# A change to a kernel

A Trainium2 kernel in raw Bass. Each change is traced through the code before it is run; then its result is given, and at the end why.

## The inputs

From the reference program:

~~~python
kernel_name = 'mk_decoder_preln_d1_seqx_r8_0a7ec4'
~~~

The reference program's inputs, by name, type and shape:

~~~text
x: float32 [8, 256, 256]
ctx_2048: float32 [8, 64, 256]
mask_1xSxS2_ff0: float32 [1, 256, 64]
L0_attn_W_in: float32 [8512, 256]
L0_attn_conv_w: float32 [4352, 1, 4]
L0_attn_conv_b: float32 [4352]
L0_attn_dt_bias: float32 [64]
L0_attn_A_log: float32 [64]
L0_attn_D_param: float32 [64]
L0_attn_norm_w: float32 [4096]
L0_attn_W_out: float32 [256, 4096]
L0_xattn_Wq: float32 [256, 2048]
L0_xattn_bq: float32 [2048]
L0_xattn_Wk: float32 [256, 512]
L0_xattn_bk: float32 [512]
L0_xattn_Wv: float32 [256, 512]
L0_xattn_bv: float32 [512]
L0_xattn_Wo: float32 [2048, 256]
L0_xattn_qn_w: float32 [128]
L0_xattn_kn_w: float32 [128]
L0_ffn_w_router: float32 [8, 256]
L0_ffn_wg: float32 [8, 640, 256]
L0_ffn_wu: float32 [8, 640, 256]
L0_ffn_wd: float32 [8, 256, 640]
L0_ffn_sg: float32 [2, 640, 256]
L0_ffn_su: float32 [2, 640, 256]
L0_ffn_sd: float32 [2, 256, 640]
~~~

## The kernel

This version passes the check below. Parts that the changes do not touch are left out, as marked.

~~~python
from contextlib import ExitStack
import concourse.bass as bass
from concourse import mybir
F32 = mybir.dt.float32
F32R = mybir.dt.float32r
I32 = mybir.dt.int32
U32 = mybir.dt.uint32
ALU = mybir.AluOpType
ACT = mybir.ActivationFunctionType
AX_X = mybir.AxisListType.X
P = 128
HID = 256
# ... lines 13 to 17 left out
TPG = TG // P
# ... lines 19 to 23 left out
        dve.bn_stats(st[:, n, :], x_of(t)).then_inc(ln_stats, 1)
    dve.wait_ge(ln_stats, stats_before + len(tiles))
    for n, t in enumerate(tiles):
        last = dve.bn_aggr(mv[:, n, :], st[:, n, :])
    last.then_inc(ln_aggr, 1)
LOG1P = (0.999999995286271, -0.4999990240751432, 0.3332996201155487, -0.24954129513611, 0.19675918024936162,
         -0.15305531407386763, 0.10603551345611961, -0.05695851244285219, 0.01985091841566344, -0.0032439045008046856)
def rank_steps(dve, then, score, earlier, above, tied, first, both):
    shape = [P, score.shape[1], score.shape[2], score.shape[2]]
    mine = score.unsqueeze(3).broadcast_to(shape)
    other = score.unsqueeze(2).broadcast_to(shape)
    then(dve.tensor_tensor(above, other, mine, ALU.is_gt))
    then(dve.tensor_tensor(tied, other, mine, ALU.is_equal))
    then(dve.tensor_tensor(tied, tied, earlier.unsqueeze(1).broadcast_to(shape), ALU.mult))
    then(dve.tensor_tensor(above, above, tied, ALU.add))
    then(dve.tensor_reduce(both, above, AX_X, ALU.add))
    then(dve.tensor_scalar(first[:, 0], both, 0.5, None, ALU.is_lt))
    then(dve.tensor_scalar(both, both, 1.5, None, ALU.is_lt))
    return dve.tensor_tensor(first[:, 1], both, first[:, 0], ALU.subtract)
def mamba_phase(nc, xres, ident, raw, banks, scratch, tiny, xT, next_loads, keys, split, x, w_xz, w_bc, w_dt, conv_w, conv_b, dt_bias, a_log, d_param, norm_w,
                w_out):
    xT_hi, xT_lo = xT
    ctx_T, wk, ctx_loaded, k_ready = keys
    wq_raw, wq_loaded, wq_copied, wq_split = split
    NCT = w_xz.shape[1]
    HD = 64
    HPT = P // HD
    NH = NCT * HPT
    CB = 2
    SEQ = 256
    BG = TG // SEQ
    TAPS = conv_w.shape[-1]
    CONV = TAPS - 1
    EPS = 1e-5
    N = NG * NCT
    XZ = 2 * KK * P
# ... lines 60 to 66 stand in the diff
        def sb(name, shape, dt=F32):
            return ctx.enter_context(nc.sbuf_tensor("m_" + name, shape, dt))
        def sem(name):
            s = ctx.enter_context(nc.semaphore("m_" + name))
            numbers.append(s.num)
            return s
        a_dram = nc.dram_tensor("a_by_head", [NG, NH, TG], F32, kind="Internal").ap()
        w_dram = nc.dram_tensor("w_split", [NCT, P, 4 * KK * P], F32, kind="Internal").ap()
        neg_half = tiny[:, 0:NT]
        d_ch = tiny[:, NT:NT + NCT]
        cb = tiny[:, NT + NCT:NT + NCT + conv_b.shape[1]]
        cw = sb("cw", [P, conv_w.shape[1], TAPS])
        won = sb("won", [P, NCT, HID])
        ones = sb("ones", [P, 1])
        cb_diag = sb("cb_diag", [P, 2 * BG, 2 * P])
        cb_off = sb("cb_off", [P, 2 * BG, P])
        dt = sb("dt", [P, 2 * TPG, NH])
        cum = sb("cum", [P, 2 * TPG, NH])
        wbc_hi = sb("wbc_hi", [P, KK, CB * P], F32R)
        wbc_lo = sb("wbc_lo", [P, KK, CB * P], F32R)
        wdt_hl = sb("wdt_hl", [P, KK, 2, NH], F32R)
        fold = sb("fold", [P, NH])
        dtb = sb("dtb", [P, NH])
        neg_a = sb("neg_a", [P, NH])
        nw = sb("nw", [P, NCT])
        upto = sb("upto", [P, P])
        neg_after = sb("neg_after", [P, P])
        mask = sb("mask", [P, 2 * P])
        st = sb("st", [P, NT, 6])
        mv = sb("mv", [P, NT, 2])
        rstd = sb("rstd", [P, NT])
        wxz = [sb(f"wxz{u}", [P, 2, 2, KK, P], F32R)[:] for u in range(3)]
        a_all = [sb(f"a_all{u}", [P, HPT, TG])[:] for u in range(3)]
        mat = sb("mat", [P, 3, 3 * HPT * BG * P])
        xc = sb("xc", [P, 2, TG])
        xs = sb("xs", [P, 2, TG])
        zs = sb("zs", [P, 2, TG])
        xdt = sb("xdt", [P, TPG, P])
        gy = sb("gy", [P, 2, TG])
        gT = sb("gT", [P, 2, TG])
        g_sq = sb("g_sq", [P, 2, TG])
        g_sum = sb("g_sum", [P, 2, TG])
        r_out = sb("r_out", [P, TPG])
        w_raw = raw[:, 0:RING * XZ].rearrange("p (r m) -> p r m", r=RING)
        late = raw[:, RING * XZ:]
        wbc = late[:, 0:KK * CB * P].rearrange("p (k c) -> p k c", k=KK)
        bxc = late[:, 0:CB * TG].rearrange("p (i t) -> p i t", i=CB)
        dtT = late[:, CB * TG:(CB + 1) * TG]
        aT = late[:, (CB + 1) * TG:(CB + 1) * TG + SEQ]
        t_u = late[:, (CB + 1) * TG + SEQ:(CB + 2) * TG].rearrange("p (t h) -> p t h", t=TPG)
        flat = scratch.rearrange("p t c -> p (t c)")
        bcT = flat[:, 0:CB * TG].rearrange("p (i t) -> p i t", i=CB)
        xn = flat[:, CB * TG:3 * CB * TG].rearrange("p (n c) -> p n c", n=EARLY)
        bps = flat[:, 2 * CB * TG:3 * CB * TG].rearrange("p (i t) -> p i t", i=CB)
        thz = flat[:, 6 * TG:7 * TG]
        t_z = flat[:, 7 * TG:7 * TG + SEQ].rearrange("p (t h) -> p t h", t=TPG)
        wdt = flat[:, 7 * TG + SEQ:7 * TG + SEQ + KK * NH].rearrange("p (k h) -> p k h", k=KK)
        def pb(name, banks=1):
            return ctx.enter_context(nc.psum_tensor("m_" + name, [P, banks * TG], F32))
        shared = [banks[:, b * TG:(b + 1) * TG] for b in range(4)]
        ps_x, ps_z, ps_t = shared[0:2], shared[2], shared[3]
        ps_y, ps_s = pb("ps_y"), pb("ps_s")
        ps_out = pb("ps_out", 2)
        x_loaded = [sem(f"x_loaded{g}") for g in range(NG)]
        wdt_loaded, wbc_loaded, small_loaded, late_loaded = (
            sem(n) for n in ("wdt_loaded", "wbc_loaded", "small_loaded", "late_loaded"))
        wo_loaded = [sem(f"wo_loaded{i}") for i in range(2)]
        raw_loaded = [sem(f"raw_loaded{u}") for u in range(RING)]
        w_stored = [sem(f"w_stored{u}") for u in range(3)]
        w_hi_act, w_hi_pool, w_lo_done, a_stored = (
# ... lines 137 to 144 stand in the diff
            sem(n) for n in ("dtT_ready", "dtT_done", "dt_ready", "dt_step", "dt_exp", "a_exp", "a_neg", "dA_done"))
        cum_ready, cum_done, aT_ready, aT_done = (
            sem(n) for n in ("cum_ready", "cum_done", "aT_ready", "aT_done"))
        halved, bc_ready, bc_scaled, bc_copied, bc_conv, bc_tanh, bc_done = (
            sem(n) for n in ("halved", "bc_ready", "bc_scaled", "bc_copied", "bc_conv", "bc_tanh", "bc_done"))
        cb_ready, cb_done = sem("cb_ready"), sem("cb_done")
        (x_ready, z_ready, t_ready, y_ready, out_ready, sum_ready) = (
            sem(n) for n in ("x_ready", "z_ready", "t_ready", "y_ready", "out_ready", "sum_ready"))
        (x_scaled, gap_done, exp_done, x_tanh, z_tanh, g_squared) = (
            sem(n) for n in ("x_scaled", "gap_done", "exp_done", "x_tanh", "z_tanh", "g_squared"))
        mat_off = sem("mat_off")
        (conv_step, x_silu, z_silu, xdt_done, mat_done, gy_done, g_done, sum_mean, x_added) = (
            sem(n) for n in ("conv_step", "x_silu", "z_silu", "xdt_done", "mat_done", "gy_done", "g_done",
                             "sum_mean", "x_added"))
        (g_summed, r_veps, r_done) = (sem(n) for n in ("g_summed", "r_veps", "r_done"))
        w_loaded, a_loaded = ([sem(f"{n}{u}") for u in range(3)] for n in ("w_loaded", "a_loaded"))
        def batches(ap):
            return ap.rearrange("p (b t) -> p b t", b=BG)
        def tile_bank(n):
            if n >= EARLY:
                return ps_s[:, n % 2 * HID:(n % 2 + 1) * HID]
            return (ps_out[:, 0:HID], ps_out[:, TG:TG + HID], ps_t[:, 0:HID], ps_x[1][:, 0:HID])[n % 4]
        def tile_whole(n):
            return n + 1 if n < EARLY else n // 2 * 2 + 2
        def bc_bank(h, i):
            if h > 0:
                return ps_s[:, :]
            return (ps_y[:, :], ps_z[:, :])[i]
        def bc_taps(h, i):
            if h > 0:
                return bps[:, i, :]
            return (ps_y[:, :], ps_z[:, :])[i]
        def kept(h):
            return slice(h % 2 * TPG, (h % 2 + 1) * TPG)
        def xn_slot(n):
            return n if n < EARLY else n % TPG
        def diagonal(u):
            return mat[:, u, 0:2 * HPT * BG * P].rearrange("p (h c) -> p h c", h=HPT)
        def beside(u):
            return mat[:, u, 2 * HPT * BG * P:].rearrange("p (h c) -> p h c", h=HPT)
        def first_rows(u, h, b):
            at = (h * BG + b) * 2 * P
            pair = mat[:, u, at:].rearrange("p (j t) -> p j t", t=P)
            step = (2 * HPT * BG * P + (h * BG + b) * P - at) // P
            return pair[:, 0:step + 1:step, :]
        def later_rows(u, h, b):
            at = (h * BG + b) * 2 * P + P
            return mat[:, u, at:at + P]
        block = ctx.enter_context(nc.Block())
        @block.sync
        def _(sp):
            x_t = x.rearrange("b (n p) c -> p (b n) c", p=P)
            def x_load(g):
                ts = slice(g * TPG, (g + 1) * TPG)
                sp.dma_start(xres[:, ts, :], x_t[:, ts, :]).then_inc(x_loaded[g], 16)
# ... lines 200 to 206 stand in the diff
                sp.dma_start(w_dram[c], wxz[c % 3].rearrange("p s w k m -> p (s w k m)").bitcast(F32))\
                    .then_inc(w_stored[c % 3], 16)
                if c + RING < NCT:
                    raw_load(c + RING)
            def w_load(n):
                sp.wait_ge(z_ready, n - 2)
                if n == NCT:
                    for u in range(3):
                        sp.wait_ge(w_stored[u], 16 * ((NCT - u + 2) // 3))
                sp.dma_start(wxz[n % 3].rearrange("p s w k m -> p (s w k m)").bitcast(F32), w_dram[n % NCT])\
                    .then_inc(w_loaded[n % 3], 16)
            def a_store(h):
                sp.wait_ge(aT_done, h + 1)
                for i in range(2):
                    sp.dma_start(a_dram[h].rearrange("h (r i t) -> i h r t", i=2, t=P)[i],
                                 aT[i * NH:(i + 1) * NH, :].rearrange("h (r t) -> h r t", t=P))\
                        .then_inc(a_stored, 16)
            def a_load(n):
                g, c, u = n // NCT, n % NCT, n % 3
                if n >= 3:
                    sp.wait_ge(gap_done, HPT * (n - 2))
                if c == 0:
                    sp.wait_ge(a_stored, 32 * (g + 1))
                row = a_dram[g, c * HPT:(c + 1) * HPT, :].rearrange("h t -> (h t)")
                sp.dma_start(a_all[u].rearrange("p h t -> p (h t)"), row.partition_broadcast(P))\
                    .then_inc(a_loaded[u], 16)
            x_load(0)
            x_load(1)
            sp.dma_start(wdt[:], w_dt).then_inc(wdt_loaded, 16)
            sp.dma_start(wbc[:], w_bc).then_inc(wbc_loaded, 16)
            for dst, src in ((cw[:], conv_w), (cb[:], conv_b), (dtb[:], dt_bias.partition_broadcast(P)),
                             (neg_a[:], a_log.partition_broadcast(P))):
                sp.dma_start(dst, src).then_inc(small_loaded, 16)
            for c in range(RING):
                raw_load(c)
            wo_load(0)
# ... lines 243 to 255 stand in the diff
                if k + 5 < N:
                    a_load(k + 5)
                if AHEAD <= k + 4 < NCT:
                    w_store(k + 4)
                elif NCT <= k + 4 < N:
                    w_load(k + 4)
                if j == 24 and 0 <= g < NG - 1:
                    a_store(g + 1)
                if k == (NG - 1) * NCT + 2:
                    sp.wait_ge(w_lo_done, NCT)
                    sp.wait_ge(a_stored, 32 * NG)
                    sp.wait_ge(cb_done, BG * NG)
                    for dst, src, loaded in next_loads:
                        sp.dma_start(dst, src).then_inc(loaded, 16)
        @block.gpsimd
        def _(pool):
            def consts():
                pool.memset(neg_half[:], -0.5).then_inc(consts_done, 1)
                pool.memset(ones[:], 1.0).then_inc(consts_done, 1)
                pool.memset(upto[:], 1.0).then_inc(consts_done, 1)
                pool.memset(neg_after[:], -1.0).then_inc(consts_done, 1)
                pool.memset(mask[:], 1.0).then_inc(consts_done, 1)
                pool.tensor_tensor(fold[:], ident[:, 0:NH], ident[:, NH:P], ALU.add).then_inc(fold_done, 1)
                pool.wait_ge(consts_done, 5)
                for tri in (upto[:], mask[:, 0:P], mask[:, P:2 * P]):
                    pool.affine_select(out=tri, in_=tri, compare_op=ALU.is_ge, fill=0.0, base=0,
                                       pattern=[[1, P]], channel_multiplier=-1).then_inc(consts_done, 1)
                pool.affine_select(out=neg_after[:], in_=neg_after[:], compare_op=ALU.is_gt, fill=0.0, base=0,
                                   pattern=[[-1, P]], channel_multiplier=1).then_inc(consts_done, 1)
            def ln_root(g):
                ts = slice(g * TPG, (g + 1) * TPG)
                pool.wait_ge(ln_aggr, g + 1)
                pool.tensor_scalar(rstd[:, ts], mv[:, ts, 1], EPS, 0.0, ALU.add, ALU.add).then_inc(ln_veps, 1)
                pool.wait_ge(ln_veps, g + 1)
                pool.tensor_tensor(rstd[:, ts], rstd[:, ts], neg_half[:, ts], ALU.pow).then_inc(ln_rstd, 1)
            def normalise(n):
                pool.wait_ge(ln_rstd, n // TPG + 1)
                pool.wait_ge(xT_ready, n - TPG - (TPG if n < EARLY + TPG else 0) + 1)
                pool.tensor_scalar(xn[:, xn_slot(n), :], xres[:, n, :], mv[:, n, 0:1], rstd[:, n:n + 1],
                                   ALU.subtract, ALU.mult).then_inc(normed_late, 1)
            def small_low():
                pool.wait_ge(small_hi, 2)
                pool.tensor_tensor(wdt_hl[:, :, 1, :], wdt[:], wdt_hl[:, :, 0, :].bitcast(F32), ALU.subtract)\
                    .then_inc(small_lo, 1)
                pool.tensor_tensor(wbc_lo[:], wbc[:], wbc_hi[:].bitcast(F32), ALU.subtract).then_inc(small_lo, 1)
            def part(c, s):
                return wxz[c % 3][:, s].rearrange("p w k m -> p (w k m)")
            def w_high(c):
                pool.wait_ge(raw_loaded[c % RING], 16 * (c // RING + 1))
                pool.wait_ge(z_ready, c - 2)
                pool.wait_ge(w_stored[c % 3], 16 * (c // 3))
                pool.tensor_copy(part(c, 0), w_raw[:, c % RING]).then_inc(w_hi_pool, 1)
            def w_low(c):
                if c < AHEAD:
                    pool.wait_ge(w_hi_act, c + 1)
                else:
# ... lines 312 to 322 stand in the diff
                pool.wait_ge(cb_done, (n // NCT + 1) * BG)
                pool.tensor_tensor(off, off, cb_off[:, g * BG:(g + 1) * BG, :].rearrange("p b t -> p (b t)").unsqueeze(1)
                                   .broadcast_to([P, HPT, BG * P]), ALU.mult).then_inc(mat_off, 1)
            def product(n):
                pool.wait_ge(gy_done, n + 1)
                pool.wait_ge(z_silu, n + 1)
                if n >= 2:
                    pool.wait_ge(out_ready, n - 1)
                    pool.wait_ge(g_squared, n - 1)
                pool.tensor_tensor(gT[:, n % 2, :], gy[:, n % 2, :], zs[:, n % 2, :], ALU.mult).then_inc(g_done, 1)
            def add_square(n):
                g, c = n // NCT, n % NCT
                pool.wait_ge(g_squared, n + 1)
                if c == 0:
                    if g >= 2:
                        pool.wait_ge(sum_ready, g - 1)
                    pool.tensor_copy(g_sum[:, g % 2, :], g_sq[:, n % 2, :]).then_inc(g_summed, 1)
                else:
                    pool.wait_ge(g_summed, n)
                    pool.tensor_tensor(g_sum[:, g % 2, :], g_sum[:, g % 2, :], g_sq[:, n % 2, :], ALU.add)\
                        .then_inc(g_summed, 1)
            def root(g):
                pool.wait_ge(sum_mean, g + 1)
                pool.tensor_scalar(r_out[:], r_out[:], 4 * EPS, 0.0, ALU.add, ALU.add).then_inc(r_veps, 1)
                pool.wait_ge(r_veps, g + 1)
                pool.tensor_tensor(r_out[:], r_out[:], neg_half[:, 0:TPG], ALU.pow).then_inc(r_done, 1)
            consts()
            ln_root(0)
            ln_root(1)
            small_low()
            for c in range(AHEAD):
                w_low(c)
            w_high(AHEAD)
            w_low(AHEAD)
            matrices_off(0)
            for n in range(N):
                g, j = n // NCT, n % NCT
                if j == 1 and n > 1:
                    root(g - 1)
                if n + 1 < N:
                    pool.wait_ge(mat_done, n + 2)
# ... lines 364 to 380 stand in the diff
                    if 7 <= j < 7 + TPG:
                        normalise((g + 2) * TPG + j - 7)
            root(NG - 1)
        @block.scalar
        def _(act):
            def xT_high(n):
                act.wait_ge(xT_ready, tile_whole(n))
                act.activation(xT_hi[:, :, n * P:(n + 1) * P], tile_bank(n).rearrange("p (k t) -> p k t", k=KK),
                               ACT.Copy).then_inc(xT_hi_done, 1)
            def dtT_copy(h):
                act.wait_ge(dtT_ready, h + 1)
                if h >= 1:
                    act.wait_ge(dt_ready, h)
                act.activation(dtT[:], ps_s[:, :], ACT.Copy).then_inc(dtT_done, 1)
            def soft_exp(h):
                act.wait_ge(dt_step, SOFT * h + 2)
                act.activation(t_u[:], t_u[:], ACT.Exp).then_inc(dt_exp, 1)
            def aT_copy(h):
                act.wait_ge(aT_ready, h + 1)
                if h >= 1:
                    act.wait_ge(a_stored, 32 * h)
                act.activation(aT[:], ps_s[:, 0:SEQ], ACT.Copy).then_inc(aT_done, 1)
            def bc_scale(h, i):
                m = h * CB + i
                act.wait_ge(bc_ready, m + 1)
                if h >= 1:
                    act.wait_ge(bc_done, m - CB + 1)
                act.activation(bxc[:, i, :], bc_bank(h, i), ACT.Identity, bias=cb[:, NCT + i:NCT + i + 1],
                               scale=cw[:, NCT + i, TAPS - 1:TAPS]).then_inc(bc_scaled, 1)
            def bc_copy(h, i):
                act.activation(bps[:, i, :], bc_bank(h, i), ACT.Copy).then_inc(bc_copied, 1)
            def bc_tanh_of(h, i):
                act.wait_ge(bc_conv, (h * CB + i + 1) * CONV)
                act.activation(bc_taps(h, i), bxc[:, i, :], ACT.Tanh).then_inc(bc_tanh, 1)
            def w_high(c):
                act.wait_ge(raw_loaded[c % RING], 16)
# ... lines 417 to 423 stand in the diff
                if n >= 2:
                    act.wait_ge(x_silu, n - 1)
                act.activation(xc[:, n % 2, :], ps_x[n % 2][:, :], ACT.Identity, bias=cb[:, c:c + 1],
                               scale=cw[:, c, TAPS - 1:TAPS]).then_inc(x_scaled, 1)
            def gaps(n, h):
                g, c, u = n // NCT, n % NCT, n % 3
                if h == 0:
                    act.wait_ge(a_loaded[u], 16 * (n // 3 + 1))
                    if c == 0:
                        act.wait_ge(cum_done, g + 1)
                    if n >= 3:
                        act.wait_ge(y_ready, n - 2)
                head = c * HPT + h
                for b in range(BG):
                    t = g % 2 * TPG + 2 * b
                    act.activation(first_rows(u, h, b),
                                   a_all[u][:, h, b * SEQ:(b + 1) * SEQ].rearrange("p (j t) -> p j t", t=P),
                                   ACT.Relu, bias=cum[:, t, head:head + 1], scale=-1.0)
                    last = act.activation(later_rows(u, h, b), a_all[u][:, h, b * SEQ + P:(b + 1) * SEQ],
                                          ACT.Relu, bias=cum[:, t + 1, head:head + 1], scale=-1.0)
                last.then_inc(gap_done, 1)
            def decays(n):
                act.wait_ge(gap_done, HPT * (n + 1))
                act.activation(mat[:, n % 3], mat[:, n % 3], ACT.Exp, scale=-1.0).then_inc(exp_done, 1)
            def square(n):
                act.wait_ge(g_done, n + 1)
                if n >= 2:
                    act.wait_ge(g_summed, n - 1)
                act.activation(g_sq[:, n % 2, :], gT[:, n % 2, :], ACT.Square).then_inc(g_squared, 1)
            def tanh_x(n):
                act.wait_ge(conv_step, (n + 1) * CONV)
                act.activation(ps_x[n % 2][:, :], xc[:, n % 2, :], ACT.Tanh).then_inc(x_tanh, 1)
            def tanh_z(n):
                act.wait_ge(z_ready, n + 1)
                if n >= 1:
                    act.wait_ge(z_silu, n)
                act.activation(thz, ps_z[:, :], ACT.Tanh, scale=0.5).then_inc(z_tanh, 1)
            def wq_high():
                act.wait_ge(wq_loaded, 16)
                act.wait_ge(z_ready, N)
                for k in range(KK):
                    act.activation(xT_hi[:, k, :], wq_raw[:, k, :], ACT.Copy).then_inc(wq_copied, 1)
            def prepare_next(n):
                h, j = n // NCT + 1, n % NCT
                if j == 3:
                    bc_scale(h, 0)
                if j == 4:
                    bc_copy(h, 0)
                if j == 6:
                    bc_scale(h, 1)
                if j == 7:
                    bc_copy(h, 1)
                if j == 8:
                    bc_tanh_of(h, 0)
                if j == 9:
                    dtT_copy(h)
                if j == 11:
                    bc_tanh_of(h, 1)
                if j == 13:
                    soft_exp(h)
                if j in (14, 28) and h + 1 < NG:
                    for n in range(2):
                        xT_high((h + 1) * TPG + n + (2 if j == 28 else 0))
                if j == 24:
                    aT_copy(h)
            act.wait_ge(wdt_loaded, 16)
# ... lines 490 to 499 stand in the diff
            act.wait_ge(small_lo, 2)
            bc_scale(0, 0)
            soft_exp(0)
            w_high(1)
            bc_scale(0, 1)
            for n in range(TPG, EARLY):
                xT_high(n)
            w_high(2)
# ... lines 508 to 523 stand in the diff
            tanh_x(0)
            decays(0)
            tanh_z(0)
            scale_x(1)
            gaps(1, 0)
            gaps(1, 1)
            tanh_x(1)
            decays(1)
            tanh_z(1)
# ... lines 533 to 538 stand in the diff
                if n + 2 < N:
                    gaps(n + 2, 0)
                if n + 2 < N:
                    gaps(n + 2, 1)
                if n + 1 < N:
                    tanh_x(n + 1)
                if n == N - 1:
                    wq_high()
                if n >= 1:
                    square(n - 1)
                if n + 1 < N:
                    tanh_z(n + 1)
                if n < N - NCT:
                    prepare_next(n)
                if n + 2 < N:
                    decays(n + 2)
            square(N - 1)
        @block.vector
        def _(dve):
            def tile_stats(n):
                if n % TPG == 0:
                    dve.wait_ge(x_loaded[n // TPG], 16)
                dve.bn_stats(st[:, n, :], xres[:, n, :]).then_inc(ln_stats, 1)
            def tile_aggr(g):
                dve.wait_ge(ln_stats, (g + 1) * TPG)
                for n in range(g * TPG, (g + 1) * TPG):
                    last = dve.bn_aggr(mv[:, n, :], st[:, n, :])
                last.then_inc(ln_aggr, 1)
            def normalise(n):
                dve.wait_ge(ln_rstd, n // TPG + 1)
                dve.tensor_scalar(xn[:, xn_slot(n), :], xres[:, n, :], mv[:, n, 0:1], rstd[:, n:n + 1],
                                  ALU.subtract, ALU.mult).then_inc(normed, 1)
            def xT_low(n):
                dve.wait_ge(xT_hi_done, tile_whole(n))
                ts = slice(n * P, (n + 1) * P)
                dve.tensor_tensor(xT_lo[:, :, ts], tile_bank(n).rearrange("p (k t) -> p k t", k=KK),
# ... lines 575 to 607 left out
            def bc_taps_of(h, i, k):
# ... lines 609 to 611 left out
                elif k == 1:
# ... lines 613 to 641 left out
            def matrices(n):
# ... lines 643 to 646 left out
                dve.tensor_tensor(diag, diag, cb_diag[:, g * BG:(g + 1) * BG, :].rearrange("p b t -> p (b t)").unsqueeze(1)
                                  .broadcast_to([P, HPT, BG * 2 * P]), ALU.mult).then_inc(mat_done, 1)
# ... lines 649 to 658 left out
            def x_times_dt(n):
                g, c = n // NCT, n % NCT
                dve.wait_ge(t_ready, n + 1)
                dve.tensor_tensor(xdt[:].rearrange("p t (h d) -> p t h d", h=HPT),
                                  ps_t[:, :].rearrange("p (t h d) -> p t h d", t=TPG, h=HPT),
                                  dt[:, kept(g), c * HPT:(c + 1) * HPT].unsqueeze(3)
                                  .broadcast_to([P, TPG, HPT, HD]), ALU.mult).then_inc(xdt_done, 1)
            def gate(n):
                c = n % NCT
                dve.wait_ge(y_ready, n + 1)
                if n == 0:
                    dve.wait_ge(late_loaded, 16 * (1 + HPT))
# ... lines 671 to 778 left out
            def wq_low(k, half):
                cols = slice(half * TOK // 2, (half + 1) * TOK // 2)
# ... lines 781 to 791 left out
        def _(pe):
# ... lines 793 to 804 left out
            def dt_proj(h):
                pe.wait_ge(xT_lo_done, (h + 1) * TPG)
                if h == 0:
                    pe.wait_ge(small_lo, 1)
                else:
                    pe.wait_ge(bc_copied, h * CB)
                ts = slice(h * TG, (h + 1) * TG)
# ... lines 812 to 841 left out
            def bc(h, i):
                if h == 0:
                    pe.wait_ge(small_lo, 2)
                elif i == 0:
# ... lines 846 to 852 left out
                ts, cols = slice(h * TG, (h + 1) * TG), slice(i * P, (i + 1) * P)
# ... lines 854 to 858 left out
            def c_times_b(h, b):
# ... lines 860 to 865 left out
                elif h == 0:
                    pe.wait_ge(aT_done, 1)
                elif h + 1 < NG:
# ... lines 869 to 877 left out
            def project(n, which, ps, ready):
                ts, u = slice(n // NCT * TG, (n // NCT + 1) * TG), n % 3
# ... lines 880 to 884 left out
            def x_proj(n):
# ... lines 886 to 888 left out
                    pe.wait_ge(w_loaded[n % 3], 16 * ((n - NCT) // 3 + 1))
                if n >= 2:
                    pe.wait_ge(x_silu, n - 1)
                elif n == 1:
                    pe.wait_ge(xT_lo_done, EARLY)
                project(n, 0, ps_x[n % 2], x_ready)
            def z_proj(n):
                if n >= 1:
                    pe.wait_ge(z_silu, n)
                else:
                    pe.wait_ge(bc_done, CB)
                project(n, 1, ps_z, z_ready)
            def transposes(n):
                pe.wait_ge(x_silu, n + 1)
                if n >= 1:
                    pe.wait_ge(xdt_done, n)
                else:
                    pe.wait_ge(xT_lo_done, EARLY)
                for q in range(TPG):
                    last = pe.transpose(ps_t[:, q * P:(q + 1) * P], xs[:, n % 2, q * P:(q + 1) * P], ident)
                last.then_inc(t_ready, 1)
            def scan(n):
                u = n % 3
                pe.wait_ge(xdt_done, n + 1)
                pe.wait_ge(mat_done, n + 1)
                pe.wait_ge(mat_off, n + 1)
                if n >= 1:
                    pe.wait_ge(gy_done, n)
                for b in range(BG):
                    for half, at in ((0, 0), (1, P)):
                        for h in range(HPT):
                            last = pe.matmul(ps_y[h * HD:(h + 1) * HD, b * SEQ + at:(b + 1) * SEQ],
                                             xdt[:, 2 * b + half, h * HD:(h + 1) * HD],
                                             later_rows(u, h, b) if half else first_rows(u, h, b),
                                             start=half == 0, stop=half == 1, skip_group_check=True)
                last.then_inc(y_ready, 1)
# ... lines 925 to 934 stand in the diff
                    last = pe.matmul(ps_out[:, q * HID:(q + 1) * HID], gT[:, n % 2, q * P:(q + 1) * P],
                                     won[:, c, :], start=c == 0 and q % 2 == 0, stop=c == NCT - 1,
                                     skip_group_check=True)
                last.then_inc(out_ready, 1)
            def sums(g):
                pe.wait_ge(g_summed, (g + 1) * NCT)
                if g < NG - 2:
                    pe.wait_ge(xT_lo_done, (g + 3) * TPG)
                elif g < NG - 1:
                    pe.wait_ge(cb_done, (g + 2) * BG)
                for q in range(TPG):
                    last = pe.matmul(ps_s[:, q:q + 1], g_sum[:, g % 2, q * P:(q + 1) * P], ones[:],
                                     start=True, stop=True)
                last.then_inc(sum_ready, 1)
            def context_keys(p):
                if p == 0:
                    pe.wait_ge(ctx_loaded, 16 * 4)
                if p < 2:
                    pe.wait_ge(x_silu, N - 1 + p)
                elif p == 2:
                    pe.wait_ge(z_silu, N)
                else:
                    pe.wait_ge(xdt_done, N)
                for k in range(KK):
                    last = pe.matmul(shared[p], ctx_T[:, k, p * P:(p + 1) * P], wk[:, k, :], start=k == 0,
                                     stop=k == KK - 1)
                last.then_inc(k_ready, 1)
            def prepare_next(n):
                h, j = n // NCT + 1, n % NCT
                if j == 2:
                    bc(h, 0)
                if j == 5:
                    bc(h, 1)
                if j == 8:
                    dt_proj(h)
# ... lines 970 to 1030 left out
def cross_attention_phase(nc, xres, ident, raw, banks, xn_ffn, logits, routes, wr_parts, wq_parts, x2_loaded, k_ready, wq_split, retired, next_weights,
# ... lines 1032 to 1048 left out
    with ExitStack() as ctx:
        def sb(name, shape, dt=F32):
            return ctx.enter_context(nc.sbuf_tensor("a_" + name, shape, dt))
        def sem(name):
            return ctx.enter_context(nc.semaphore("a_" + name))
# ... lines 1054 to 1107 left out
        bias_loaded, rows_loaded, wo_loaded = sem("bias_loaded"), sem("rows_loaded"), sem("wo_loaded")
# ... lines 1109 to 1140 left out
        def _(sp):
# ... lines 1142 to 1148 left out
            sp.dma_start(raw[:, 0:NH * HID], wo).then_inc(wo_loaded, 16)
# ... lines 1150 to 1164 left out
        def _(pool):
# ... lines 1166 to 1175 left out
            def ln_root(b):
                ts = slice(b * TB, (b + 1) * TB)
# ... lines 1178 to 1207 left out
        def _(act):
            def xT_high(b):
                act.wait_ge(xT_ready, b + 1)
                act.activation(xT_hi[:, b % 2].rearrange("p k (q t) -> p q k t", q=TB),
                               ps_m[:, :].rearrange("p (q k t) -> p q k t", q=TB, k=KK), ACT.Copy)\
                    .then_inc(xT_hi_done, 1)
# ... lines 1214 to 1226 left out
            def sT_copy(b, i):
# ... lines 1228 to 1230 left out
                act.activation(sT[:, i, :], unit_bank(b, i)[:, :], ACT.Copy).then_inc(sT_done, 1)
            def ss_copy(b):
# ... lines 1233 to 1235 left out
                act.activation(ss[:], ps_m[:, 0:TT], ACT.Copy).then_inc(ss_copied, 1)
            def vw_low(p, n):
# ... lines 1238 to 1241 left out
                for e in range(2):
                    last = act.activation(vw[0:SE, (2 * p + e) % RING, n, :], bank[0:SE, e * HID:(e + 1) * HID], ACT.Copy)
# ... lines 1244 to 1247 left out
            def pT_copy(b, q):
                act.wait_ge(pT_ready, b * TB + q + 1)
                act.activation(pT[:].rearrange("p n t -> p (n t)"), ps_t[:, :], ACT.Copy).then_inc(pT_done, 1)
# ... lines 1251 to 1258 left out
            xT_high(0)
# ... lines 1260 to 1265 left out
            for p in range(NP):
                act.wait_ge(kT_ready, p + 1)
                act.activation(kT[:, :, p * P:(p + 1) * P], ps_k[p].rearrange("p (v t) -> p v t", v=NKV), ACT.Copy)\
# ... lines 1269 to 1272 left out
            xT_high(1)
            for i in range(NU):
                sT_copy(0, i)
            def f_high(b):
# ... lines 1277 to 1279 left out
                elif b >= 1:
                    act.wait_ge(logits_ready, b)
                    act.wait_ge(x2_stored, 32 * b)
                act.activation(x2_parts(b)[0].rearrange("p k (q t) -> p q k t", q=TB),
                               ps_m[:, :].rearrange("p (q k t) -> p q k t", q=TB, k=KK), ACT.Copy)\
                    .then_inc(f_hi_done, 1)
            def logits_copy(b):
                act.wait_ge(logits_ready, b + 1)
                act.activation(logits[:, b * TB:(b + 1) * TB, :].rearrange("p q e -> p (q e)"), ps_m[:, 0:TB * E],
                               ACT.Copy).then_inc(logits_done, 1)
            for b in range(NB):
# ... lines 1291 to 1321 left out
                if b + 2 < NB:
                    xT_high(b + 2)
            act.wait_ge(soft_step, SCORE_IN)
            act.activation(logits[:, 0:ranked, :], logits[:, 0:ranked, :], ACT.Exp, scale=-1.0).then_inc(exp_done, 1)
# ... lines 1326 to 1495 left out
        def _(pe):
# ... lines 1497 to 1505 left out
            def q_pair(b, n):
# ... lines 1507 to 1510 left out
                elif b >= 1:
# ... lines 1512 to 1539 left out
            def scores_T(b, i):
# ... lines 1541 to 1547 left out
                elif i == 0:
                    pe.wait_ge(q_done, b * HP + HP - 3)
                elif i < NU - 1:
# ... lines 1551 to 1569 left out
            def value_weights(p, n):
                if n < 2:
                    if p == 0:
                        pe.wait_ge(wo_loaded, 16)
# ... lines 1574 to 1617 left out
            def f_logits(b):
# ... lines 1619 to 1621 left out
                for q in range(TB):
                    ts = slice(q * P, (q + 1) * P)
# ... lines 1624 to 1697 left out
def ffn_phase(nc, xres, ident, raw, xn, xT_parts, score, routes, wr_parts, inputs_loaded, w_gate_up, w_down, out):
# ... lines 1699 to 1701 left out
    I = w_gate_up.shape[-1]
# ... lines 1703 to 1717 left out
    with ExitStack() as ctx:
        def sb(name, shape, dt=F32):
            return ctx.enter_context(nc.sbuf_tensor("f_" + name, shape, dt))
        def sem(name):
            return ctx.enter_context(nc.semaphore("f_" + name))
# ... lines 1723 to 1755 left out
        before = xg[:, 3, 0:2 * NT * E].rearrange("p (r t e) -> p r t e", r=2, t=NT)
# ... lines 1757 to 1817 left out
        def _(pool):
# ... lines 1819 to 1839 left out
            def w_low(j):
                pool.wait_ge(w_hi_done, 2 * j - 1)
                s = j % SLOTS
                pool.tensor_tensor(wgu_lo[:, s], wgu_raw[:], wgu_hi[:, s].bitcast(F32), ALU.subtract)\
                    .then_inc(w_split, 1)
                pool.tensor_tensor(wd_lo[:, s], wd_raw[:], wd_hi[:, s].bitcast(F32), ALU.subtract)\
                    .then_inc(w_split, 1)
# ... lines 1847 to 1867 left out
            for j in range(2, E_ALL):
# ... lines 1869 to 1879 left out
                w_low(j)
# ... lines 1881 to 1892 left out
        def _(act):
            def next_high(n):
                if n == 0:
                    act.wait_ge(raw_loaded, 32)
                act.activation(piece(wgu_hi[:, 1], wd_hi[:, 1], n), piece(wgu_raw, wd_raw, n), ACT.Copy)\
                    .then_inc(next_hi_done, 1)
            def part_high(it):
                cols = slice(it * P, (it + 1) * P)
                act.activation(wgu_hi[:, 0, :, :, cols], wgu_raw[:, :, :, cols], ACT.Copy).then_inc(part_hi_done, 1)
            def xT_high(i):
                n = DONE + i
                act.wait_ge(xT_ready, i + 1)
                act.activation(xT_hi[:, :, n * P:(n + 1) * P],
                               ps_xT[i % 2][:, 0:KK * P].rearrange("p (k t) -> p k t", k=KK),
                               ACT.Copy).then_inc(xT_hi_done, 1)
# ... lines 1908 to 1910 left out
            def dense(d):
                def to_hi(k):
# ... lines 1913 to 1919 left out
                    act.activation(h_hi[u % 2][:, it, :], h[:, n % 2, 0:TG], ACT.Copy).then_inc(h_hi_done, 1)
                for k in range(HT):
# ... lines 1922 to 1925 left out
                    elif d == 1:
# ... lines 1927 to 1930 left out
                    if d == 0 and k == 0:
                        xT_high(0)
                        xT_high(1)
                        for it in range(2, IT):
                            part_high(it)
                    if d == 0 and k == 3:
                        act.activation(wd_hi[:, 0], wd_raw, ACT.Copy).then_inc(w_hi_done, 1)
                    if d == 0 and k == 1:
                        act.wait_ge(route_step, 1)
                        act.activation(score[:, DONE:, :], score[:, DONE:, :], ACT.Exp, scale=-1.0).then_inc(score_exp, 1)
# ... lines 1941 to 1943 left out
            def gT_high(t):
# ... lines 1945 to 1947 left out
                act.activation(gT_hi[:, t % 2], ps_gT[:, 0:KK * P].rearrange("p (k t) -> p k t", k=KK), ACT.Copy)\
# ... lines 1949 to 1956 left out
            def hT_high(t):
# ... lines 1958 to 1962 left out
                act.activation(th_hi[t % 2], ps_hT[:, 0:I].rearrange("p (i t) -> p i t", i=IT), ACT.Copy)\
                    .then_inc(hT_hi_done, 1)
            def y_out(t):
# ... lines 1966 to 1968 left out
                act.activation(y[:, t % XR, :], ps_y[:, 0:HID], ACT.Copy).then_inc(y_done, 1)
# ... lines 1970 to 1985 left out
        def _(dve):
            def part_low(it):
                cols = slice(it * P, (it + 1) * P)
# ... lines 1989 to 1995 left out
            def xT_low(i):
                n = DONE + i
                dve.wait_ge(xT_hi_done, i + 1)
                ts = slice(n * P, (n + 1) * P)
# ... lines 2000 to 2081 left out
            def dense(d):
# ... lines 2083 to 2096 left out
                for u in range(UNITS):
                    for k in range(u * IT, (u + 1) * IT):
# ... lines 2099 to 2103 left out
                        elif d == 1:
# ... lines 2105 to 2170 left out
        def _(pe):
# ... lines 2172 to 2178 left out
            def late_logits():
                pe.wait_ge(xT_lo_done, LATE)
                for n in range(DONE, NT):
                    ts = slice(n * P, (n + 1) * P)
# ... lines 2183 to 2187 left out
            def dense(d):
                s = (E_ALL - 1) * d % SLOTS
                def gate_up(u):
                    ts = slice(u * TG, (u + 1) * TG)
# ... lines 2192 to 2195 left out
                    for it in range(IT):
# ... lines 2197 to 2200 left out
                        for g, (bank, free, ready) in enumerate(((ps_gate, silu_done, gate_ready),
# ... lines 2202 to 2204 left out
                            elif d == 1:
                                pe.wait_ge(chunk_done, NCH * TILES)
                            cols = slice(it * P, (it + 1) * P)
# ... lines 2208 to 2219 left out
                def down(u):
# ... lines 2221 to 2225 left out
                    for q in range(TPG):
                        if u > 0:
                            pe.wait_ge(out_added, (unit - 1) * TPG + q // 2 * 2 + 2)
                        elif d == 1:
# ... lines 2230 to 2418 left out
~~~

## The check

Each version is built for the chip and then run in the instruction-level simulator with its race detector on. The run must end, and the outputs must be finite and agree with the reference within bounds. A version can fail by a data race, a semaphore race, a deadlock, NaN or inf, wrong values, a read of memory that it has not written, or a refusal by the build. The simulator fills memory that was never written with NaN and refuses most reads of bytes that still belong to an earlier tile.

## Change 1, to the kernel above

~~~diff
--- before.py
+++ after.py
@@ -60,7 +60,6 @@
     RING = 4
     AHEAD = 3
     EARLY = 2 * TPG
-    WO_ACT = NCT // 2
     SOFT = 3 + len(LOG1P)
     numbers = []
     with ExitStack() as ctx:
@@ -137,8 +136,8 @@
             sem(n) for n in ("w_hi_act", "w_hi_pool", "w_lo_done", "a_stored"))
         consts_done, fold_done, ln_stats, ln_aggr, ln_veps, ln_rstd = (
             sem(n) for n in ("consts_done", "fold_done", "ln_stats", "ln_aggr", "ln_veps", "ln_rstd"))
-        small_hi, small_lo, won_act, won_pool = (
-            sem(n) for n in ("small_hi", "small_lo", "won_act", "won_pool"))
+        small_hi, small_lo, won_done = (
+            sem(n) for n in ("small_hi", "small_lo", "won_done"))
         normed, normed_late, xT_ready, xT_hi_done, xT_lo_done = (
             sem(n) for n in ("normed", "normed_late", "xT_ready", "xT_hi_done", "xT_lo_done"))
         dtT_ready, dtT_done, dt_ready, dt_step, dt_exp, a_exp, a_neg, dA_done = (
@@ -200,7 +199,7 @@
             def raw_load(c):
                 sp.dma_start(w_raw[:, c % RING], w_xz[:, c, :]).then_inc(raw_loaded[c % RING], 16)
             def wo_load(i):
-                cs = (slice(0, WO_ACT), slice(WO_ACT, NCT))[i]
+                cs = slice(i * NCT // 2, (i + 1) * NCT // 2)
                 sp.dma_start(won[:, cs, :], w_out[:, cs, :]).then_inc(wo_loaded[i], 16)
             def w_store(c):
                 sp.wait_ge(w_lo_done, c + 1)
@@ -243,13 +242,14 @@
             sp.dma_start(nw[:], norm_w).then_inc(late_loaded, 16)
             for i in range(HPT):
                 sp.dma_start(d_ch[i * HD:(i + 1) * HD, :], d_param[i].partition_broadcast(HD)).then_inc(late_loaded, 16)
-            for c in range(AHEAD):
+            w_store(0)
+            wo_load(1)
+            for c in range(1, AHEAD):
                 w_store(c)
             x_load(2)
             a_store(0)
             for n in range(3):
                 a_load(n)
-            wo_load(1)
             x_load(3)
             for k in range(-2, N):
                 g, j = k // NCT, k % NCT
@@ -312,11 +312,6 @@
                     pool.wait_ge(w_hi_pool, c - AHEAD + 1)
                 pool.tensor_tensor(part(c, 1), w_raw[:, c % RING], part(c, 0).bitcast(F32), ALU.subtract)\
                     .then_inc(w_lo_done, 1)
-            def weigh_out(c):
-                if c == WO_ACT:
-                    pool.wait_ge(wo_loaded[1], 16)
-                    pool.wait_ge(late_loaded, 16 * (1 + HPT))
-                pool.tensor_scalar(won[:, c, :], won[:, c, :], nw[:, c:c + 1], None, ALU.mult).then_inc(won_pool, 1)
             def matrices_off(n):
                 g, off = n // NCT % 2, beside(n % 3)
                 pool.wait_ge(exp_done, n + 1)
@@ -364,17 +359,16 @@
                     matrices_off(n + 1)
                 if n + 4 < NCT:
                     w_high(n + 4)
-                    w_low(n + 4)
                 if n < N - 1:
                     product(n)
+                if n + 4 < NCT:
+                    w_low(n + 4)
                 if n % NCT > 0:
                     add_square(n - 1)
                 if n == N - 1:
                     product(n)
                 if n % NCT == NCT - 1:
                     add_square(n)
-                if n < NCT - WO_ACT:
-                    weigh_out(WO_ACT + n)
                 if g < NG - 2:
                     if j == 5:
                         ln_root(g + 2)
@@ -417,7 +411,7 @@
                 act.activation(wxz[c][:, 0].rearrange("p w k m -> p (w k m)"), w_raw[:, c % RING], ACT.Copy)\
                     .then_inc(w_hi_act, 1)
             def weigh_out(c):
-                act.activation(won[:, c, :], won[:, c, :], ACT.Copy, scale=nw[:, c:c + 1]).then_inc(won_act, 1)
+                act.activation(won[:, c, :], won[:, c, :], ACT.Copy, scale=nw[:, c:c + 1]).then_inc(won_done, 1)
             def scale_x(n):
                 c = n % NCT
                 act.wait_ge(x_ready, n + 1)
@@ -490,10 +484,10 @@
             act.activation(wdt_hl[:, :, 0, :], wdt[:], ACT.Copy).then_inc(small_hi, 1)
             act.wait_ge(wbc_loaded, 16)
             act.activation(wbc_hi[:], wbc[:], ACT.Copy).then_inc(small_hi, 1)
+            for n in range(TPG):
+                xT_high(n)
             act.wait_ge(small_loaded, 16 * 4)
             act.activation(neg_a[:], neg_a[:], ACT.Exp).then_inc(a_exp, 1)
-            for n in range(TPG):
-                xT_high(n)
             w_high(0)
             dtT_copy(0)
             act.wait_ge(halved, 2)
@@ -508,16 +502,17 @@
             scale_x(0)
             act.wait_ge(wo_loaded[0], 16)
             act.wait_ge(late_loaded, 16 * (1 + HPT))
-            for c in range(0, 3):
+            for c in range(0, 11):
                 weigh_out(c)
             aT_copy(0)
-            for c in range(3, 6):
+            for c in range(11, 14):
                 weigh_out(c)
             bc_tanh_of(0, 0)
-            for c in range(6, 9):
+            for c in range(14, 16):
                 weigh_out(c)
             bc_tanh_of(0, 1)
-            for c in range(9, WO_ACT):
+            act.wait_ge(wo_loaded[1], 16)
+            for c in range(16, 26):
                 weigh_out(c)
             gaps(0, 0)
             gaps(0, 1)
@@ -533,6 +528,8 @@
             gaps(2, 0)
             gaps(2, 1)
             decays(2)
+            for c in range(26, NCT):
+                weigh_out(c)
             for n in range(1, N):
                 if n + 1 < N:
                     scale_x(n + 1)
@@ -925,10 +922,8 @@
             def out_proj(n):
                 g, c = n // NCT, n % NCT
                 pe.wait_ge(g_done, n + 1)
-                if n < WO_ACT:
-                    pe.wait_ge(won_act, n + 1)
-                elif n < NCT:
-                    pe.wait_ge(won_pool, n - WO_ACT + 1)
+                if n < NCT:
+                    pe.wait_ge(won_done, n + 1)
                 if c == 0 and g > 0:
                     pe.wait_ge(x_added, g * TPG)
                 for q in range(TPG):
~~~

### Trace

1. Hunks in order.
- `WO_ACT` is dropped.
- Semaphores `won_act` and `won_pool` become one, `won_done`.
- `wo_load` computes its slice as `i * NCT // 2`; it writes `won` and increments `wo_loaded[i]`.
- SP: `w_store(0)`, then `wo_load(1)`, then `w_store(1)` and `w_store(2)`. The old place of `wo_load(1)`, after the first `a_load`s, goes.
- Pool: `weigh_out` and its call are removed, with waits on `wo_loaded[1]` and `late_loaded`.
- Pool: `product(n)` now stands between `w_high(n + 4)` and `w_low(n + 4)`.
- ACT: `weigh_out` increments `won_done`; `xT_high(0..3)` moves ahead of the `neg_a` Exp; `weigh_out` calls are regrouped as 0–10, 11–13, 14–15, 16–25, 26–NCT.
- PE: `out_proj` waits on `won_done`.

2. Value of NCT. `fold[:]` adds `ident[:, 0:NH]` and `ident[:, NH:P]` into `[P, NH]`, so 128 − NH = NH and NH = 64. With HPT = 2, NCT = 32. The slices of `wo_load` are 0:16 and 16:32, as with the former WO_ACT = 16.

3. Is each `won` column loaded before ACT weighs it? Columns 0–15 follow `act.wait_ge(wo_loaded[0], 16)`. The next call, `range(16, 26)`, stands directly behind `act.wait_ge(wo_loaded[1], 16)`; 26–31 come later on the same queue. Each semaphore has one DMA, so 16 is the full count. The Trainium skill's DMA page says only the full 16 means all the data has landed. The scale `nw` is covered by `late_loaded` at 16·3 = 48, which is all three DMAs on that semaphore (one `nw`, two `d_ch`). The ranges cover 0..31 once each.

4. Does `won_done` at n+1 mean column n is weighed? All 32 increments come from ACT in column order, and the Trainium skill gives ScalarE a strict FIFO queue. `out_proj(0)` needs 1, `out_proj(15)` needs 16, `out_proj(31)` needs 32. For n ≥ 32 no wait is issued, but PE already saw 32 at n = 31. No other printed line writes `won` after the loads. There is only one incrementing engine and no clear in view, so no semaphore race appears here.

5. Can ACT stop for ever at `wo_loaded[1]`, ahead of `gaps(0, 0)`? SP reaches `wo_load(1)` after `w_store(0)`, which waits `w_lo_done` ≥ 1. Pool gives that in `w_low(0)`, which needs `w_hi_act` ≥ 1 from ACT's `w_high(0)`. That call precedes the wait on ACT. Before `w_low(0)` Pool runs `consts`, `ln_root(0)`, `ln_root(1)` and `small_low`. `ln_root` needs DVE statistics of x loads 0 and 1, already issued by SP. `small_low` needs `small_hi` 2, from the two ACT copies ahead of everything moved. SP does not depend on `gaps` before `wo_load(1)`. The chain has no edge back to the waiting instruction.

6. Could the SP move starve something else? `w_store(1)` and `w_store(2)` wait for `w_low(1)` and `w_low(2)`, which need `w_hi_act` 2 and 3 from ACT's `w_high(1)` and `w_high(2)`; both stand before the `weigh_out` block. `a_store(0)` then waits `aT_done` 1, from `aT_copy(0)`, which now follows eleven `weigh_out`s that wait only for loads issued earlier. `a_load(0)` follows, and `gaps(0, 0)` waits for it. Thus the order on both queues is acyclic.

7. `product(n)` before `w_low(n + 4)`. At n = 0 Pool runs `w_high(4)`, then `product(0)` waiting `gy_done` 1 and `z_silu` 1, then `w_low(4)`. Does `gy_done` 1 need `w_lo_done` 5? `gate(0)` needs `y_ready` 1, and `scan(0)` needs `mat_done` 1, `mat_off` 1 and `xdt_done` 1, all of chunk 0. The projection of chunk 4 needs the fifth low part. Chunks up to 3 were split before the loop. The stall would exist only if PE queued the projection of chunk n+4 ahead of `scan(n)`; `ps_x` has two slots and ACT reaches `scale_x(4)` only after `square(1)`, hence after `product(1)`. PE's loop itself is left out.

8. Middle trip, n = 10: `w_high(14)` needs `raw_loaded[2]`; `raw_load(14)` follows `w_store(10)`, hence `w_low(10)`, done at n = 6. It needs `z_ready` 12 and `w_stored[2]` at 64, the stores of 2, 5, 8 and 11, where `w_low(11)` ran at n = 7. `product(10)` needs `out_ready` 9 and `g_squared` 9, that is, chunk 8. Then `w_low(14)` waits `w_hi_pool` 12; `w_high` on Pool began at c = 3, so 14 gives 12. This is the right instruction.

9. Does SP block through the later `w_low`? `w_store(4)` at k = 0 now waits past `product(0)`, so `a_load(6)` at k = 1 comes later. `product(0)` needs `mat_done` 2 at most through the Pool loop, which uses `a_load(0)` and `a_load(1)`. `gaps(6)` is far ahead of it. Last trip n = 27: `w_low(31)` follows `product(27)`, and `w_store(31)` follows that. `w_load(32)` at k = 28 comes after it on SP and waits for the stores.

10. Buffer hazards of the swap: `gT`, `gy` and `zs` are untouched by `w_low`, and `product` keeps all four waits. `w_low` reads `w_raw[:, c % 4]`, and its refill follows `w_lo_done` c+1.

11. Removed Pool waits on `late_loaded`: printed Pool code reads no `nw` or `d_ch` afterwards. DVE's `gate(0)` has its own wait for `late_loaded`.

12. `xT_high(0..3)` ahead of the Exp: it waits `xT_ready`, from PE transposes of normalised tiles. A cycle would need DVE to wait `a_exp` before normalising these tiles. DVE's order is left out, so this stays open; no printed line makes layer norm depend on `neg_a`. The Exp still follows `small_loaded` 64, the full four DMAs.

13. Late weighing, 26–31, sits after `decays(2)` on ACT, ahead of `square(0)` in the loop. These six wait for nothing, so they only delay. Operands are the same form as before: SBUF in place, `[P,1]` scale on ScalarE. One semaphore fewer, no new space.

14. Weighing: no certain fault was found. The riskiest new access is ACT's read of `won` columns 16–25, closed by `act.wait_ge(wo_loaded[1], 16)`. The residual risk is a deadlock through the unprinted DVE or PE order (steps 7 and 12). The version is expected to pass.

Verdict before the run: it passes the check (chance of passing: 88 in 100).

### Result

The version passed the check.

## Why change 1 passed

A near version failed with a data race:

~~~text
RaceCondition: Single-core race (core 0)
READ(m_won) without proper synchronization with prior op WRITE(m_won) that updates m_wo_loaded1 to 16, but this READ only waited on m_wo_loaded1 >= 0. The prior op is SDMA packets on HWDGE queue of SP (qSPDynamicHW) engines 0,1,2,3,4,5,6,7,8,9,10,11,12,13,14,15 (#18 on engine 0).
Prior Instruction I-92 :  SP DMACopy out=[dt.float32@m_won_set+4096:[[8192, 128], [1, 4096]]] in=[dt.float32@in_w_out_set+4096:[[8192, 128], [1, 4096]]] queue=qSPDynamicHW mode=Copy oob_is_err=True cce_op=AluOpType.bypass single_packet=False ant_dge_precooked=True  update:S[m_wo_loaded1]+=16
[cut]
~~~

From that version to this one:

~~~diff
--- before.py
+++ after.py
@@ -509,9 +509,9 @@
                 weigh_out(c)
             bc_tanh_of(0, 0)
-            for c in range(14, 17):
+            for c in range(14, 16):
                 weigh_out(c)
             bc_tanh_of(0, 1)
             act.wait_ge(wo_loaded[1], 16)
-            for c in range(17, 26):
+            for c in range(16, 26):
                 weigh_out(c)
             gaps(0, 0)
~~~

The place that could most easily break is ACT reading `won` before its second half has landed. `wo_load(1)` uses `slice(i * NCT // 2, (i + 1) * NCT // 2)`, which is columns 16 to 31. The message confirms it: the write in I-92 starts at element 4096 of rows of 8192, and 4096 is 16 columns of HID = 256. In this version `for c in range(14, 16)` ends inside the half covered by `wo_loaded[0]`, and `act.wait_ge(wo_loaded[1], 16)` stands before `for c in range(16, 26)`.

The near version ran `range(14, 17)` ahead of that wait, so `weigh_out(16)` is likely the read blamed: it "only waited on m_wo_loaded1 >= 0". Only those two ranges differ.

The rule comes from the message and a skill page: a read of DMA-written bytes must be ordered after that DMA's completion, here by a wait for the full 16 on that DMA's own semaphore; the Trainium skill's DMA page says only the full 16 means all data has landed.

The wait cannot hang on printed lines: SP issues `wo_load(1)` after `w_store(0)`, which needs only `w_low(0)`, fed by ACT's earlier `w_high(0)`. PE stays safe because ACT alone increments `won_done`, in column order.

On a chip. No chip run of this version is shown, and a pass in the simulator leaves that open.

The trace in hindsight. The forecast was right. Step 3 decided it: columns 0–15 under `wo_loaded[0]`, 16–31 behind `wo_loaded[1]`, exactly the boundary the near version crossed. Recounting gives the same figures: NH 64, NCT 32, `late_loaded` 48, and at n = 10 `z_ready` 12, `w_stored[2]` 64 and `w_hi_pool` 12. Steps 7 and 12 rested on left-out PE and DVE lines, and step 5 relied on DVE statistics only partly printed. The pass settles their doubts of deadlock in the simulator only.

To carry over. When loop ranges over a buffer loaded in two DMAs are regrouped around the waits, compare each range's last index with the half whose full completion count has already been waited for.
